# A change to a kernel

A Trainium2 kernel in raw Bass. Each change is traced through the code before it is run; then its result is given, and at the end why.

## The inputs

From the reference program:

~~~python
kernel_name = 'mk_adj_ffn_d1_adj_r2_1a12fd'
~~~

The reference program's inputs, by name, type and shape:

~~~text
x: float32 [1354, 256]
adj: int32 [1354, 1354]
L0_gnn_W_self: float32 [256, 256]
L0_gnn_b_self: float32 [256]
L0_gnn_W_nb: float32 [256, 256]
L0_gnn_b_nb: float32 [256]
L0_gnn_W_comb: float32 [512, 256]
L0_gnn_b_comb: float32 [256]
L0_ffn_positions: float32 [128, 256]
L0_ffn_scales: float32 [128]
L0_ffn_value_weight: float32 [128, 256, 256]
L0_ffn_out_W: float32 [256, 256]
L0_ffn_out_b: float32 [256]
~~~

## The kernel

This version passes the check below. Parts that the changes do not touch are left out, as marked.

~~~python
from contextlib import ExitStack
import concourse.bass as bass
from concourse import mybir
F32 = mybir.dt.float32
F32R = mybir.dt.float32r
BF16 = mybir.dt.bfloat16
I32 = mybir.dt.int32
ALU = mybir.AluOpType
ACT = mybir.ActivationFunctionType
P = 128
EPS = 1e-5
SOFTEN = 0.1
LOWEST = -3.0e38
PAIR = 2
# ... lines 15 to 21 stand in the diff
MASKS_MADE_AT = (6, 8, 12)
MASKS_AT = (8, 10)
A11, A12, A21, A22, S1, S2, S3, S4 = range(8)
B11, B12, B21, B22, T1, T2, T3, T4 = range(8)
# ... lines 26 to 28 left out
def gnn_ffn(nc, x, adj, W_self, b_self, W_nb, b_nb, W_comb, b_comb,
            positions, scales, value_weight, out_W, out_b, out):
    T, D = x.shape
    N = value_weight.shape[0]
    K = D // P
    TILES = -(-T // P)
    FULL = T // P
    TAIL = T - FULL * P
    LAST = TILES - 1
    CHUNKS = N // PAIR
    FINAL = CHUNKS - 1
    assert D == 2 * P and N == P and TAIL and TILES == PLAIN + 2 * SETS and CHUNKS % 2 == 0
    def rows(t):
        return P if t < FULL else TAIL
# ... lines 43 to 47 left out
    with ctx:
        def sb(name, shape, dt=F32):
            return ctx.enter_context(nc.sbuf_tensor(name, shape, dt))
        def sem(name):
            return ctx.enter_context(nc.semaphore(name))
# ... lines 53 to 55 left out
        PLAIN_AT = SETS * 8 * P
        t_hi = sb("t_hi", [P, PLAIN_AT + PLAIN * D], F32R)
        t_lo = sb("t_lo", [P, PLAIN_AT + PLAIN * D], F32R)
        y_hi = sb("y_hi", [P, TILES, D + 2], F32R)
        y_lo = sb("y_lo", [P, TILES, D], F32R)
        adj_sb = sb("adj_sb", [P, ADJ_RING, T], I32)
        mask = sb("mask", [P, 2, TILES * P], BF16)
        maskT = sb("maskT", [P, 2, TILES, P], F32R)
        attn = sb("attn", [P, TILES, N])
        attn_cur = sb("attn_cur", [P, 2, TILES, PAIR])
# ... lines 66 to 75 left out
        xs = early[:, 6 * D:10 * D].rearrange("p (t k c) -> p t k c", t=4, k=K)
# ... lines 77 to 82 left out
        scales_bc = sb("scales_bc", [P, N])
# ... lines 84 to 86 left out
        posT = sb("posT", [P, K, N])
        posT_sq = sb("posT_sq", [P, K, N])
        pos_norm = sb("pos_norm", [P, N])
# ... lines 90 to 93 left out
        ones = sb("ones", [P, P])
        eps = sb("eps", [P, 1])
        stats = sb("stats", [P, TILES, 6])
        mv = sb("mv", [P, TILES, 2])
        std = sb("std", [P, TILES])
        rstd = sb("rstd", [P, TILES])
        shift = sb("shift", [P, TILES])
# ... lines 101 to 106 stand in the diff
        xT_hi = t_hi[:, 0:K * T].rearrange("p (k t) -> p k t", k=K)
        xT_lo = t_lo[:, 0:K * T].rearrange("p (k t) -> p k t", k=K)
        v_hi = [v_hi0[:], flat(y_hi)[:, 0:16 * P].rearrange("p (b n c) -> p b n c", b=8, n=PAIR)]
        v_lo = [v_lo0[:], flat(y_lo)[:, 0:16 * P].rearrange("p (b n c) -> p b n c", b=8, n=PAIR)]
        scaled = [adj_sb[:, t, 0:PAIR * D].bitcast(F32).rearrange("p (n d) -> p n d", n=PAIR) for t in range(PLAIN)]
        set_acc = [[flat(skip if q < 2 else normed)[:, (2 * (q % 2) + h) * FRONT * P:(2 * (q % 2) + h + 1) * FRONT * P]
                    .rearrange("p (b c) -> p b c", b=FRONT) for h in range(2)] for q in range(SETS)]
# ... lines 114 to 125 left out
        adj_in = [sem(f"adj_in{r}") for r in range(ADJ_RING)]
        v_in = [sem(f"v_in{b}") for b in range(2)]
# ... lines 128 to 132 left out
        weights_dve = sem("weights_dve")
# ... lines 134 to 146 left out
        mask_made = sem("mask_made")
        mask_turned = sem("mask_turned")
# ... lines 149 to 152 left out
        std2 = sem("std2")
        scale2 = sem("scale2")
# ... lines 155 to 157 left out
        xT2_hi = sem("xT2_hi")
        xT2_lo = sem("xT2_lo")
        s_mixed = sem("s_mixed")
        s_hi_made = sem("s_hi_made")
        pair_made = sem("pair_made")
        cross = sem("cross")
# ... lines 164 to 169 stand in the diff
        z_norm_made = sem("z_norm_made")
        residual_made = sem("residual_made")
        v_mixed = sem("v_mixed")
        v_hi_raw = sem("v_hi_raw")
        v_hi_mix = sem("v_hi_mix")
        v_made = sem("v_made")
        attn_cur_made = sem("attn_cur_made")
        set_front = sem("set_front")
        set_done = sem("set_done")
        set_half = sem("set_half")
        set_added = sem("set_added")
        plain_done = sem("plain_done")
        plain_scaled = sem("plain_scaled")
        plain_added = sem("plain_added")
# ... lines 184 to 201 left out
        turn2_bank = [bank[4 + t % 2] for t in range(LAST)] + [bank[7]]
        CROSS = K * P
# ... lines 204 to 219 left out
        def t_tile(t):
            at = PLAIN_AT + t * D if t < PLAIN else ((t - PLAIN) // 2 * 8 + (t - PLAIN) % 2 * 2) * P
            return slice(at, at + D)
# ... lines 223 to 236 left out
        def _(sp):
            for dst, src, signal in (
# ... lines 239 to 250 left out
                sp.dma_start(dst, src).then_inc(signal, 16)
            for i in range(TILES):
                if i >= ADJ_RING:
                    sp.wait_ge(mask_made, i - ADJ_RING + 1)
                sp.dma_start(adj_sb[0:rows(i), i % ADJ_RING, :], adj[tok(i), :]).then_inc(adj_in[i % ADJ_RING], 16)
                if i < 2:
                    sp.dma_start(v_raw[:, i], V_v[:, i * PAIR:(i + 1) * PAIR]).then_inc(v_in[i], 16)
                if i == 1:
                    sp.dma_start(w_out[:], out_W.rearrange("(b p) d -> p b d", p=P)).then_inc(rest_in, 16)
                    sp.dma_start(b_out_bc[:], out_b.partition_broadcast(P)).then_inc(rest_in, 16)
                    sp.dma_start(scales_bc[:], scales.partition_broadcast(P)).then_inc(rest_in, 16)
            with nc.Fori(0, CHUNKS // 2 - 1, engines=[mybir.EngineType.SP]) as i:
                for b in range(2):
                    sp.wait_ge(v_made, i * 2 + (b + 1))
                    sp.dma_start(v_raw[:, b], V_v[:, bass.ds(i * (2 * PAIR) + (2 + b) * PAIR, PAIR)])\
                      .then_inc(v_in[b], 16)
            for j, (t, _) in enumerate(ENDS):
                sp.wait_ge(result_made, j + 1)
                sp.dma_start(out[tok(t), :], result[j % RESULTS][0:rows(t)]).then_inc(stored[j % RESULTS], 16)
# ... lines 270 to 272 left out
        def _(pool):
            steps = [0]
            def then(ins):
                steps[0] += 1
                ins.then_inc(pool_step, 1)
                pool.wait_ge(pool_step, steps[0])
            nc.gpsimd.memset(ident[:], 0.0).then_inc(consts_step, 1)
            nc.gpsimd.memset(ident16[:], 0.0).then_inc(consts_step, 1)
            nc.gpsimd.memset(ones[:], 1.0).then_inc(consts_made, 1)
            nc.gpsimd.memset(eps[:], EPS).then_inc(consts_made, 1)
            nc.gpsimd.memset(mv[:, LAST], 0.0).then_inc(consts_made, 1)
# ... lines 284 to 287 left out
            nc.gpsimd.memset(mask[:, :, T:], 0.0).then_inc(consts_made, 1)
            nc.gpsimd.memset(attn[:, LAST, :], 0.0).then_inc(consts_made, 1)
            nc.gpsimd.memset(normed[:, LAST, :], 0.0).then_inc(consts_step, 1)
            nc.gpsimd.memset(y_hi[:, :, D:D + 1].bitcast(F32), 1.0).then_inc(consts_made, 1)
            nc.gpsimd.memset(y_hi[:, :, D + 1:D + 2].bitcast(F32), 0.0).then_inc(consts_made, 1)
            for t in range(TILES):
# ... lines 294 to 297 left out
                nc.gpsimd.tensor_scalar(normed[0:r, t], x_sb[0:r, t], rstd[0:r, t:t + 1], shift[0:r, t:t + 1],
                                        ALU.mult, ALU.add).then_inc(norm1, 1)
            raw_block = lambda b, j: v_raw[:, b, :, j * P:(j + 1) * P]
            def mix_experts(c):
                b = c % 2
                if c:
                    pool.wait_ge(v_made, c)
                nc.gpsimd.tensor_tensor(v_mix[:, 2], raw_block(b, B22), raw_block(b, B12), ALU.subtract)
                then(nc.gpsimd.tensor_tensor(v_mix[:, 0], raw_block(b, B12), raw_block(b, B11), ALU.subtract))
                then(nc.gpsimd.tensor_tensor(v_mix[:, 1], raw_block(b, B22), v_mix[:, 0], ALU.subtract))
                nc.gpsimd.tensor_tensor(v_mix[:, 3], v_mix[:, 1], raw_block(b, B21), ALU.subtract).then_inc(v_mixed, 1)
            def low_raw(b):
                nc.gpsimd.tensor_tensor(v_lo[b][:, 0:4].rearrange("p j n c -> p n j c"),
                                        v_raw[:, b].rearrange("p n (j c) -> p n j c", j=4),
                                        v_hi[b][:, 0:4].bitcast(F32).rearrange("p j n c -> p n j c"), ALU.subtract)
            def low_mix(b):
                nc.gpsimd.tensor_tensor(v_lo[b][:, 4:8], v_mix[:], v_hi[b][:, 4:8].bitcast(F32), ALU.subtract)\
                  .then_inc(v_made, 1)
            def add_plain(t):
                return nc.gpsimd.tensor_tensor(plain_acc[:, t], plain_acc[:, t], scaled[t], ALU.add)
            def mix_tokens(q):
# ... lines 319 to 322 left out
                a1, a2 = xs[:, t1 % 4], xs[:, t2 % 4]
                nc.gpsimd.tensor_tensor(s_mix[:, 2], a1[:, 0], a2[:, 0], ALU.subtract)
                then(nc.gpsimd.tensor_tensor(s_mix[:, 0], a2[:, 0], a2[:, 1], ALU.add))
                then(nc.gpsimd.tensor_tensor(s_mix[:, 1], s_mix[:, 0], a1[:, 0], ALU.subtract))
                nc.gpsimd.tensor_tensor(s_mix[:, 3], a1[:, 1], s_mix[:, 1], ALU.subtract).then_inc(s_mixed, 1)
            def low_tokens(q):
                pool.wait_ge(s_hi_made, q + 1)
# ... lines 330 to 371 stand in the diff
            low_tokens(SETS - 1)
            pool.wait_ge(v_hi_mix, 2)
# ... lines 374 to 388 stand in the diff
                    pool.wait_ge(v_in[1 - b], i * 16 + (16, 32)[b])
                    pool.wait_ge(v_made, i * 2 + (b + 1))
                    nc.gpsimd.tensor_tensor(v_mix[:, 2], raw_block(1 - b, B22), raw_block(1 - b, B12), ALU.subtract)
                    nc.gpsimd.tensor_tensor(v_mix[:, 0], raw_block(1 - b, B12), raw_block(1 - b, B11), ALU.subtract)\
                      .then_inc(pool_step, 1)
                    pool.wait_ge(pool_step, i * 4 + (base - 4 + 2 * b + 1))
                    nc.gpsimd.tensor_tensor(v_mix[:, 1], raw_block(1 - b, B22), v_mix[:, 0], ALU.subtract)\
                      .then_inc(pool_step, 1)
# ... lines 397 to 428 stand in the diff
                then(add_plain(t))
                nc.gpsimd.tensor_tensor(plain_acc[:, t, 0], plain_acc[:, t, 0], plain_acc[:, t, 1], ALU.add)\
                  .then_inc(sum_pool, 1)
            def end_pair(q):
                pool.wait_ge(set_added, FINAL * SETS + q + 1)
                add = lambda o, a, b, op=ALU.add: nc.gpsimd.tensor_tensor(o, a, b, op)
# ... lines 435 to 437 left out
                then(add(f[:, low:low + 2], f[:, low:low + 2], f[:, high:high + 2]))
                then(add(f[:, at[2]], f[:, at[2]], f[:, at[4]]))
                add(f[:, at[1]], f[:, at[1]], f[:, at[2]]).then_inc(sum_pool, 1)
# ... lines 441 to 444 left out
                add(g[:, at[2]], g[:, at[2]], g[:, at[5]], ALU.subtract).then_inc(sum_pool, 1)
# ... lines 446 to 451 left out
        def _(act):
            def deviations(g):
                act.wait_ge(moments1, groups[g].stop)
                nc.scalar.activation(std[:, groups[g]], mv[:, groups[g], 1], ACT.Sqrt, bias=eps[:]).then_inc(std1, 1)
            def high_raw(b):
                nc.scalar.activation(v_hi[b][:, 0:4].rearrange("p j n c -> p n j c"),
                                     v_raw[:, b].rearrange("p n (j c) -> p n j c", j=4), ACT.Copy).then_inc(v_hi_raw, 1)
            def high_mix(b):
                nc.scalar.activation(v_hi[b][:, 4:8], v_mix[:], ACT.Copy).then_inc(v_hi_mix, 1)
# ... lines 461 to 481 left out
            nc.scalar.activation(posT_sq[:], pos_ps, ACT.Square, scale=D ** -0.5).then_inc(weights_act, 1)
            nc.scalar.activation(posT[:], pos_ps, ACT.Copy, scale=-2.0 / D).then_inc(weights_act, 1)
            def evacuate_mask(i):
                act.wait_ge(mask_turned, i + 1)
# ... lines 486 to 492 left out
            for t in range(2, TILES + 2):
# ... lines 494 to 500 left out
                nc.scalar.activation(y_hi[0:r, u, 0:D], proj_bank[u % 4][0:r, D:2 * D], ACT.Copy)\
                  .then_inc(y_hi_made, 1)
                if t in MASKS_AT:
                    evacuate_mask(MASKS_AT.index(t))
                if t == 7:
                    act.wait_ge(v_in[0], 16)
                    high_raw(0)
                if t == 11:
                    act.wait_ge(v_mixed, 1)
                    high_mix(0)
            def turned_tokens(t):
# ... lines 512 to 517 stand in the diff
                nc.scalar.activation(xs[:, t % 4], src.rearrange("p (k c) -> p k c", k=K), ACT.Copy)\
                  .then_inc(xs_made, 1)
                nc.scalar.activation(t_hi[:, t_tile(t)], src, ACT.Copy).then_inc(xT2_hi, 1)
            def high_mixed_tokens(q):
                act.wait_ge(s_mixed, q + 1)
                nc.scalar.activation(t_hi[:, (q * 8 + 4) * P:(q * 8 + 8) * P], s_mix.rearrange("p b c -> p (b c)"),
                                     ACT.Copy).then_inc(s_hi_made, 1)
            def distances(t):
# ... lines 526 to 534 stand in the diff
                r = rows(t)
                act.wait_ge(total_inv, t + 1)
                nc.scalar.activation(attn[0:r, t], attn[0:r, t], ACT.Copy, scale=total[0:r, t:t + 1])\
                  .then_inc(attn_made, 1)
            def scale_plain(to, t, cols):
                src = plain_bank.rearrange("p (j n c) -> p n j c", j=2, n=PAIR)
                for e in range(PAIR):
                    last = nc.scalar.activation(to[:, e].rearrange("p (j c) -> p j c", j=2), src[:, e], ACT.Copy,
                                                scale=cols(e))
                last.then_inc(plain_scaled, 1)
            def first_plain(t):
                act.wait_ge(plain_done, t + 1)
                act.wait_ge(attn_made, t + 1)
                scale_plain(plain_acc[:, t], t, lambda e: attn[:, t, e:e + 1])
            for s in range(TILES):
                if s + 2 < TILES:
                    evacuate_mask(s + 2)
                if s >= 1:
# ... lines 553 to 560 stand in the diff
                act.wait_ge(scale2, s + 1)
                nc.scalar.activation(normed[0:r, s], x_sb[0:r, s], ACT.Identity, scale=rstd[0:r, s:s + 1],
                                     bias=shift[0:r, s:s + 1]).then_inc(norm2, 1)
                if s == 1:
                    act.wait_ge(weights_turned, 4)
# ... lines 566 to 644 stand in the diff
                if j >= 2:
                    act.wait_ge(o_mult, j - 1)
                nc.scalar.activation(oT[:, j % 2, :, 0:r], halves(end_bank[j % 3], r), ACT.Copy).then_inc(oT_made, 1)
        @block.vector
        def _(dve):
            steps = [0]
            def then(ins):
                steps[0] += 1
                ins.then_inc(dve_step, 1)
                dve.wait_ge(dve_step, steps[0])
            def moments(g):
                for t in range(TILES)[groups[g]]:
                    r = rows(t)
                    last = nc.vector.bn_stats(stats[0:r, t], x_sb[0:r, t])
                then(last)
                for t in range(TILES)[groups[g]]:
                    r = rows(t)
                    nc.vector.bn_aggr(mv[0:r, t], stats[0:r, t]).then_inc(moments1, 1)
            def scaling(g):
                dve.wait_ge(std1, g + 1)
                then(nc.vector.reciprocal(rstd[:, groups[g]], std[:, groups[g]]))
                nc.vector.scalar_tensor_tensor(shift[:, groups[g]], mv[:, groups[g], 0], -1.0, rstd[:, groups[g]],
                                               ALU.mult, ALU.mult).then_inc(scale1, 1)
# ... lines 668 to 676 left out
            for w in range(2):
                dve.wait_ge(weights_act, 3 + w)
                nc.vector.tensor_tensor(w12_lo[:, :, w * D:(w + 1) * D],
                                        w12_bank[w].rearrange("p (k n) -> p k n", k=K),
                                        w12_hi[:, :, w * D:(w + 1) * D].bitcast(F32), ALU.subtract)\
                  .then_inc(weights_dve, 1)
            def low_tokens1(t):
                dve.wait_ge(xT1_hi, t + 1)
                nc.vector.tensor_tensor(xT_lo[:, :, tok(t)], halves(turn1_bank[t % 2], rows(t)),
                                        xT_hi[:, :, tok(t)].bitcast(F32), ALU.subtract).then_inc(xT1_lo, 1)
            for t in range(2):
                low_tokens1(t)
            dve.wait_ge(x_in[1], 16)
            moments(1)
            dve.wait_ge(weights_mult, 3)
            dve.wait_ge(b_comb_in, 16)
# ... lines 693 to 698 stand in the diff
                r = rows(i)
                nc.vector.tensor_scalar(mask[0:r, i % 2, 0:T], adj_sb[0:r, i % ADJ_RING, :], 0.0, None, ALU.is_gt)\
                  .then_inc(mask_made, 1)
            for t in range(2, TILES + 2):
# ... lines 703 to 707 left out
                r = rows(u)
# ... lines 709 to 734 left out
            def ramp_set(n):
                q, c = RAMP[n]
                dve.wait_ge(attn_made, tiles_of(q)[1] + 1)
                add_set(q, n, lambda r, t, e: attn[0:r, t, c * PAIR + e:c * PAIR + e + 1], clear=(c == 0))
            def invert_total(t):
# ... lines 740 to 766 stand in the diff
                dve.wait_ge(agg, s + 1)
                then(nc.vector.tensor_scalar(rdeg[0:r, s, 0:1], agg_bank[s % 2][0:r, D:D + 1], 1.0, None, ALU.max))
                then(nc.vector.reciprocal(rdeg[0:r, s, 1:2], rdeg[0:r, s, 0:1]))
                nc.vector.scalar_tensor_tensor(skip[0:r, s], agg_bank[s % 2][0:r, 0:D], rdeg[0:r, s, 1:2],
                                               skip[0:r, s], ALU.mult, ALU.add).then_inc(agg_read, 1)
                dve.wait_ge(agg_read, s + 1)
                then(nc.vector.scalar_tensor_tensor(x_sb[0:r, s], skip[0:r, s], 0.0, x_sb[0:r, s],
                                                    ALU.max, ALU.add))
                then(nc.vector.bn_stats(stats[0:r, s], x_sb[0:r, s]))
                nc.vector.bn_aggr(mv[0:r, s], stats[0:r, s]).then_inc(moments2, 1)
# ... lines 777 to 802 stand in the diff
            invert_total(8)
            interactions(9)
            ramp_set(1)
            squares(10)
            ramp_set(2)
            interactions(10)
            ramp_set(3)
            invert_total(9)
            invert_total(10)
            for n in range(4, 8):
                ramp_set(n)
            with nc.Fori(1, CHUNKS // 2 - 1, engines=[mybir.EngineType.DVE], hint_back_edge=True) as i:
                for b in range(2):
                    dve.wait_ge(attn_cur_made, i * 2 + (b - 1))
                    for q in range(SETS):
                        add_set(q, i * (2 * SETS) + (b * SETS + q), lambda r, t, e: attn_cur[0:r, b, t, e:e + 1])
            dve.wait_ge(attn_cur_made, FINAL - 2)
            for q in range(SETS):
                add_set(q, (FINAL - 1) * SETS + q, lambda r, t, e: attn_cur[0:r, 0, t, e:e + 1])
            def end_pair(q):
                add = lambda o, a, b, op=ALU.add: nc.vector.tensor_tensor(o, a, b, op)
                dve.wait_ge(set_added, FINAL * SETS + q + 1)
                f, g = set_acc[q]
                at, to = FIRST[q % 2], SECOND[q % 2]
                low, high = min(at[0], at[1]), min(at[2], at[3])
                add(g[:, to[2]], g[:, to[2]], g[:, to[4]])
                then(add(f[:, low:low + 2], f[:, low:low + 2], f[:, high:high + 2]))
                add(g[:, to[2]], g[:, to[2]], g[:, to[6]])
                then(add(f[:, at[2]], f[:, at[2]], f[:, at[4]]))
                then(add(g[:, to[3]], g[:, to[3]], g[:, to[2]]))
                add(f[:, at[1]], f[:, at[1]], f[:, at[2]]).then_inc(sum_dve, 1)
                add(g[:, to[2]], g[:, to[2]], g[:, to[5]], ALU.subtract).then_inc(sum_dve, 1)
            def finish(j):
                t = ENDS[j][0]
                r = rows(t)
                dve.wait_ge(o_mult, j + 1)
                dve.wait_ge(residual_made, t + 1)
                if j >= RESULTS:
                    dve.wait_ge(stored[j % RESULTS], 16 * (j // RESULTS))
                nc.vector.tensor_tensor(result[j % RESULTS][0:r], end_bank[j % 3][0:r, D:2 * D], x_sb[0:r, t], ALU.add)\
                  .then_inc(result_made, 1)
            dve.wait_ge(attn_cur_made, FINAL - 1)
            for q in range(SETS):
                add_set(q, FINAL * SETS + q, lambda r, t, e: attn_cur[0:r, 1, t, e:e + 1])
                if q == SETS - 2:
                    end_pair(q)
            finish(0)
            finish(1)
            end_pair(SETS - 1)
# ... lines 852 to 854 left out
        def _(pe):
            pe.wait_ge(consts_made, 4)
            for _ in range(WARMING):
                nc.tensor.matmul(bank[7][:, 0:P], ones[:], ones[:], start=True, stop=True)
            for w, (src, arrived) in enumerate(((w_self, w_self_in), (w_nb, w_nb_in))):
                pe.wait_ge(arrived, 16)
                for ko in range(K):
                    for kd in range(K):
                        at = (ko * K + kd) * P
                        last = nc.tensor.transpose(wT_bank[w][:, at:at + P], src[:, kd, ko::K], ident[:])
                last.then_inc(weights_turned, 1)
            for w in range(2):
                pe.wait_ge(w_comb_in[w], 16)
                pe.wait_ge(weights_act, w + 1)
                for kd in range(K):
                    for ko in range(K):
                        last = nc.tensor.matmul(w12_bank[w][:, kd * D:(kd + 1) * D], wT[:, w, ko, kd],
                                                w_comb[:, w, ko], start=(ko == 0), stop=(ko == K - 1))
                last.then_inc(weights_mult, 1)
            def turn_tokens(t, r, dst, signal):
                for k in range(K):
                    last = nc.tensor.transpose(dst[:, k * P:k * P + r], normed[0:r, t, k::K], ident[0:r, 0:r])
                last.then_inc(signal, 1)
# ... lines 878 to 881 left out
            for w in range(2):
                for k in range(K):
                    last = nc.tensor.matmul(bias_bank[:, 0:D], b_rep[:, w, k], w_comb[:, w, k],
                                            start=(w == k == 0), stop=(w == 1 and k == K - 1))
            last.then_inc(weights_mult, 1)
            pe.wait_ge(pos_in, 16)
            for k in range(K):
                last = nc.tensor.transpose(pos_bank[:, k * N:(k + 1) * N], pos[:, k::K], ident[:])
            last.then_inc(weights_turned, 1)
            def turn_mask(i):
                r = rows(i)
                pe.wait_ge(mask_made, i + 1)
                if i >= 1:
                    pe.wait_ge(maskT_made, 2 * i)
                for j in range(TILES):
                    dst = mask_banks[j // 8].bitcast(BF16)
                    at = (j % 8) * P
                    last = nc.tensor.transpose(dst[:, at:at + r], mask[0:r, i % 2, j * P:(j + 1) * P],
                                               ident16[0:r, 0:r])
                last.then_inc(mask_turned, 1)
            for t in range(2, TILES + 2):
                u = t - 2
                r = rows(u)
                if u < 2:
                    pe.wait_ge(weights_dve, 2)
# ... lines 907 to 913 left out
                for k in range(K):
                    dst, hi, lo = proj_bank[u % 4][0:r, :], xT_hi[:, k, tok(u)], xT_lo[:, k, tok(u)]
                    nc.tensor.matmul(dst, hi, w12_hi[:, k], start=(k == 0), stop=False)
                    nc.tensor.matmul(dst, hi, w12_lo[:, k], start=False, stop=False)
                    last = nc.tensor.matmul(dst, lo, w12_hi[:, k], start=False, stop=(k == K - 1))
                last.then_inc(proj, 1)
                if t < TILES:
                    pe.wait_ge(norm1, t + 1)
                    pe.wait_ge(xT1_lo, t - 1)
                    turn_tokens(t, rows(t), turn1_bank[t % 2], turned1)
                if t in MASKS_AT:
# ... lines 925 to 941 stand in the diff
            def plain_products(t, b, ks=range(K)):
                for k in ks:
                    hi, lo = t_hi[:, t_plain(t, k)], t_lo[:, t_plain(t, k)]
                    vh = v_hi[b][:, 2 * k:2 * k + 2].rearrange("p j n c -> p (j n c)")
# ... lines 946 to 948 left out
                    last = nc.tensor.matmul(plain_bank, lo, vh, start=False, stop=(k == K - 1))
                if k == K - 1:
                    last.then_inc(plain_done, 1)
            def set_products(q, b, added):
                if added is not None:
                    pe.wait_ge(set_added, added - 1)
                for j, (a, v) in enumerate(PRODUCTS):
# ... lines 956 to 960 left out
                    dst = block_at(q, j)
                    nc.tensor.matmul(dst, hi, vh, start=True, stop=False)
                    nc.tensor.matmul(dst, hi, vl, start=False, stop=False)
                    last = nc.tensor.matmul(dst, lo, vh, start=False, stop=True)
                    if j == len(PRODUCTS) - 2:
                        last.then_inc(set_front, 1)
                last.then_inc(set_done, 1)
            for s in range(TILES):
                r = rows(s)
# ... lines 970 to 974 left out
                for j in range(TILES):
                    c = rows(j)
                    if s == 0:
                        pe.wait_ge(y_made, j + 1)
                    nc.tensor.matmul(agg_bank[s % 2][0:r, 0:D + 2], maskT[0:c, s % 2, j, 0:r], y_hi[0:c, j],
                                     start=(j == 0), stop=False)
# ... lines 981 to 986 stand in the diff
                    for k in range(K):
# ... lines 988 to 995 stand in the diff
                    pe.wait_ge(rest_in, 16 * REST_LOADS)
                    pe.wait_ge(weights_dve, 3)
                    for k in range(K):
                        for b in range(K):
                            at = (k * K + b) * P
                            last = nc.tensor.transpose(out_w_bank[:, at:at + P], w_out[:, b, k * P:(k + 1) * P], ident[:])
                    last.then_inc(weights_turned, 1)
                if s >= 8:
                    pe.wait_ge(v_made, 1)
                    pe.wait_ge(xT2_lo, s - 7)
                    if s == 8:
                        pe.wait_ge(weights_act, 7)
                    else:
                        pe.wait_ge(plain_scaled, s - 8)
                    plain_products(s - 8, 0)
            def ramp_set(n):
# ... lines 1012 to 1014 left out
                pe.wait_ge(xT2_lo, tiles_of(q)[1] + 1)
                if n == 0:
                    pe.wait_ge(agg_read, TILES)
                elif n == 1:
                    pe.wait_ge(dist2, LAST)
                    pe.wait_ge(xT2_lo, LAST)
                set_products(q, c, n if n else None)
            def ramp_plain(t):
                if t == 0:
                    pe.wait_ge(dist2, TILES)
                else:
                    pe.wait_ge(plain_scaled, PLAIN + t)
# ... lines 1027 to 1041 left out
            def chunk_products(b, made, sets, plains):
                pe.wait_ge(v_made, made)
                for q in range(SETS):
                    set_products(q, b, sets + q)
                    if q < PLAIN:
                        pe.wait_ge(plain_scaled, plains + q)
# ... lines 1048 to 1056 left out
            def turn_sums(j):
                t, sums = ENDS[j]
                r = rows(t)
                if j == 0:
                    pe.wait_ge(set_added, FINAL * SETS + 3)
# ... lines 1062 to 1067 left out
                for k in range(K):
                    last = nc.tensor.transpose(end_bank[j % 3][:, k * P:k * P + r], sums[k][0:r], ident[0:r, 0:r])
                last.then_inc(o_turned, 1)
            def project_out(j):
                r = rows(ENDS[j][0])
                pe.wait_ge(oT_made, j + 1)
                for k in range(K):
                    last = nc.tensor.matmul(end_bank[j % 3][0:r, D:2 * D], oT[:, j % 2, k, 0:r], woT[:, k],
                                            start=(k == 0), stop=(k == K - 1))
                last.then_inc(o_mult, 1)
# ... lines 1078 to 1100 left out
~~~

## The check

Each version is built for the chip and then run in the instruction-level simulator with its race detector on. The run must end, and the outputs must be finite and agree with the reference within bounds. A version can fail by a data race, a semaphore race, a deadlock, NaN or inf, wrong values, a read of memory that it has not written, or a refusal by the build. The simulator fills memory that was never written with NaN and refuses most reads of bytes that still belong to an earlier tile.

## Change 1, to the kernel above

~~~diff
--- before.py
+++ after.py
@@ -15,7 +15,7 @@
 PLAIN = 3
 SETS = 4
 ADJ_RING = 3
-POOL_MASKS = 5
+POOL_MASK = 3
 WARMING = 4
 REST_LOADS = 3
 GROUP = 4
@@ -101,6 +101,7 @@
         z_norm = sb("z_norm", [P, TILES])
         rdeg = sb("rdeg", [P, TILES, 2])
         neg_max = sb("neg_max", [P, TILES])
+        peak = sb("peak", [P, TILES])
         total = sb("total", [P, TILES])
         oT = sb("oT", [P, 2, K, P])
         flat = lambda tensor: tensor[:].rearrange("p t d -> p (t d)")
@@ -164,6 +165,7 @@
         dist2 = sem("dist2")
         dist = sem("dist")
         inter = sem("inter")
+        negated = sem("negated")
         exped = sem("exped")
         total_inv = sem("total_inv")
         attn_made = sem("attn_made")
@@ -330,42 +332,42 @@
                 at = slice((q * 8 + 4) * P, (q * 8 + 8) * P)
                 nc.gpsimd.tensor_tensor(t_lo[:, at], s_mix.rearrange("p b c -> p (b c)"), t_hi[:, at].bitcast(F32),
                                         ALU.subtract).then_inc(pair_made, 1)
+            def low_turned(t):
+                pool.wait_ge(xT2_hi, t + 1)
+                nc.gpsimd.tensor_tensor(t_lo[:, t_tile(t)], xs[:, t % 4].rearrange("p k c -> p (k c)"),
+                                        t_hi[:, t_tile(t)].bitcast(F32), ALU.subtract).then_inc(xT2_lo, 1)
             def residual(t):
                 r = rows(t)
                 pool.wait_ge(norm2, t + 1)
                 nc.gpsimd.tensor_tensor(x_sb[0:r, t], x_sb[0:r, t], b_out_bc[0:r, :], ALU.add)\
                   .then_inc(residual_made, 1)
-            def make_mask(i):
-                pool.wait_ge(adj_in[i % ADJ_RING], 16 * (i // ADJ_RING + 1))
-                if i >= 2:
-                    pool.wait_ge(mask_turned, i - 1)
-                r = rows(i)
-                nc.gpsimd.tensor_scalar(mask[0:r, i % 2, 0:T], adj_sb[0:r, i % ADJ_RING, :], 0.0, None, ALU.is_gt)\
-                  .then_inc(mask_made, 1)
             pool.wait_ge(v_in[0], 16)
             mix_experts(0)
             pool.wait_ge(v_hi_raw, 1)
             low_raw(0)
             pool.wait_ge(v_hi_mix, 1)
             low_mix(0)
+            pool.wait_ge(adj_in[POOL_MASK % ADJ_RING], 16 * (POOL_MASK // ADJ_RING + 1))
+            pool.wait_ge(mask_turned, POOL_MASK - 1)
+            pool.wait_ge(mask_made, POOL_MASK)
+            nc.gpsimd.tensor_scalar(mask[:, POOL_MASK % 2, 0:T], adj_sb[:, POOL_MASK % ADJ_RING, :], 0.0, None,
+                                    ALU.is_gt).then_inc(mask_made, 1)
             pool.wait_ge(rest_in, 16 * REST_LOADS)
-            pool.wait_ge(mask_made, POOL_MASKS)
             for s in range(TILES):
                 r = rows(s)
-                if POOL_MASKS <= s + 3 < TILES:
-                    make_mask(s + 3)
+                if s >= 1:
+                    low_turned(s - 1)
                 if s in (6, 8, 10):
                     low_tokens((s - 6) // 2)
                 if s in (5, 7, 9):
                     mix_tokens((s - 5) // 2)
-                if s >= 8:
-                    for t in range((s - 8) * 3, (s - 8) * 3 + 3):
-                        residual(t)
+                if s == LAST:
+                    pool.wait_ge(v_in[1], 16)
+                    mix_experts(1)
                 pool.wait_ge(scale2, s + 1)
                 nc.gpsimd.tensor_scalar(z_norm[0:r, s:s + 1], mv[0:r, s, 1:2], rstd[0:r, s:s + 1], rstd[0:r, s:s + 1],
                                         ALU.mult, ALU.mult).then_inc(z_norm_made, 1)
-            pool.wait_ge(v_in[1], 16)
-            mix_experts(1)
+            low_turned(LAST)
             mix_tokens(SETS - 1)
             pool.wait_ge(v_hi_raw, 2)
             low_raw(1)
@@ -374,15 +376,17 @@
             low_mix(1)
             pool.wait_ge(v_in[0], 32)
             mix_experts(2)
-            for t in (0, 1):
+            for t in range(4):
+                residual(t)
+            pool.wait_ge(v_hi_raw, 3)
+            low_raw(0)
+            pool.wait_ge(v_hi_mix, 3)
+            low_mix(0)
+            for t in range(2):
                 pool.wait_ge(plain_scaled, PLAIN + t + 1)
                 add_plain(t).then_inc(plain_added, 1)
-            pool.wait_ge(v_hi_raw, 3)
-            low_raw(0)
-            pool.wait_ge(plain_scaled, 2 * PLAIN)
-            add_plain(2).then_inc(plain_added, 1)
-            pool.wait_ge(v_hi_mix, 3)
-            low_mix(0)
+            for t in range(4, LAST - 1):
+                residual(t)
             base = steps[0]
             with nc.Fori(1, CHUNKS // 2 - 1, engines=[mybir.EngineType.Pool]) as i:
                 for b in range(2):
@@ -397,32 +401,34 @@
                     pool.wait_ge(pool_step, i * 4 + (base - 4 + 2 * b + 2))
                     nc.gpsimd.tensor_tensor(v_mix[:, 3], v_mix[:, 1], raw_block(1 - b, B21), ALU.subtract)\
                       .then_inc(v_mixed, 1)
+                    pool.wait_ge(plain_scaled, i * (2 * PLAIN) + b * PLAIN)
+                    pool.wait_ge(plain_added, i * (2 * PLAIN) + ((b - 1) * PLAIN - 1))
+                    add_plain(2).then_inc(plain_added, 1)
                     pool.wait_ge(v_hi_raw, i * 2 + (b + 2))
                     low_raw(1 - b)
-                    pool.wait_ge(plain_scaled, i * (2 * PLAIN) + (b * PLAIN + 1))
-                    pool.wait_ge(plain_added, i * (2 * PLAIN) + (b - 1) * PLAIN)
-                    add_plain(0).then_inc(plain_added, 1)
                     pool.wait_ge(v_hi_mix, i * 2 + (b + 2))
                     low_mix(1 - b)
-                    for t in (1, 2):
+                    for t in (0, 1):
                         pool.wait_ge(plain_scaled, i * (2 * PLAIN) + (b * PLAIN + t + 1))
                         add_plain(t).then_inc(plain_added, 1)
             steps[0] = base + 4 * (CHUNKS // 2 - 2)
             c = FINAL - 1
             pool.wait_ge(v_in[1], 8 * CHUNKS)
             mix_experts(FINAL)
+            pool.wait_ge(plain_scaled, c * PLAIN)
+            pool.wait_ge(plain_added, (c - 1) * PLAIN - 1)
+            add_plain(2).then_inc(plain_added, 1)
             pool.wait_ge(v_hi_raw, c + 2)
             low_raw(1)
-            pool.wait_ge(plain_scaled, c * PLAIN + 1)
-            pool.wait_ge(plain_added, (c - 1) * PLAIN)
-            add_plain(0).then_inc(plain_added, 1)
             pool.wait_ge(v_hi_mix, c + 2)
             low_mix(1)
-            for t in (1, 2):
+            for t in (0, 1):
                 pool.wait_ge(plain_scaled, c * PLAIN + t + 1)
                 add_plain(t).then_inc(plain_added, 1)
             residual(LAST - 1)
             residual(LAST)
+            pool.wait_ge(plain_scaled, FINAL * PLAIN)
+            add_plain(2).then_inc(plain_added, 1)
             def end_plain(t):
                 pool.wait_ge(plain_scaled, FINAL * PLAIN + t + 1)
                 pool.wait_ge(plain_added, (FINAL - 2) * PLAIN + t + 1)
@@ -512,6 +518,7 @@
                 act.wait_ge(turned2, t + 1)
                 if t >= 4:
                     act.wait_ge(cross, t - 3)
+                    act.wait_ge(xT2_lo, t - 3)
                 if t - 4 >= PLAIN:
                     act.wait_ge(s_mixed, (t - 4 - PLAIN) // 2 + 1)
                 src = turn2_bank[t][:, 0:K * P]
@@ -526,9 +533,15 @@
                 r = rows(t)
                 act.wait_ge(dist2, t + 1)
                 nc.scalar.activation(attn[0:r, t], attn[0:r, t], ACT.Sqrt, scale=float(D)).then_inc(dist, 1)
-            def exponents(t):
-                r = rows(t)
-                act.wait_ge(inter, t + 1)
+            def exponents(a, b):
+                r = rows(b - 1)
+                act.wait_ge(inter, b)
+                nc.scalar.activation(neg_max[0:r, a:b], peak[0:r, a:b], ACT.Copy, scale=-1.0).then_inc(negated, 1)
+                act.wait_ge(negated, (3, 7, 9, 10, 11).index(b) + 1)
+                for t in range(a, b):
+                    exponent(t)
+            def exponent(t):
+                r = rows(t)
                 nc.scalar.activation(attn[0:r, t], attn[0:r, t], ACT.Exp, bias=neg_max[0:r, t:t + 1],
                                      accum_out=total[0:r, t:t + 1]).then_inc(exped, 1)
             def weights(t):
@@ -553,8 +566,8 @@
                     turned_tokens(s - 1)
                 if s in (6, 8, 10):
                     high_mixed_tokens((s - 6) // 2)
-                if s >= 3:
-                    distances(s - 3)
+                if s >= 2:
+                    distances(s - 2)
                 r = rows(s)
                 act.wait_ge(moments2, s + 1)
                 nc.scalar.activation(std[0:r, s:s + 1], mv[0:r, s, 1:2], ACT.Sqrt, bias=eps[0:r]).then_inc(std2, 1)
@@ -566,79 +579,94 @@
                     nc.scalar.activation(woT[:], out_w_bank.rearrange("p (k n) -> p k n", k=K), ACT.Copy)\
                       .then_inc(weights_act, 1)
                 if s == 6:
-                    for t in range(3):
-                        exponents(t)
+                    exponents(0, 3)
                 if s == 7:
                     for t in range(3):
                         weights(t)
                 if s == 9:
-                    for t in range(3, 7):
-                        exponents(t)
+                    exponents(3, 7)
                 if s == 10:
                     for t in range(3, 7):
                         weights(t)
                 if s >= 8:
                     first_plain(s - 8)
-            turned_tokens(LAST)
-            distances(8)
-            distances(9)
             act.wait_ge(v_in[1], 16)
             act.wait_ge(agg, TILES)
             high_raw(1)
             act.wait_ge(v_mixed, 2)
             high_mix(1)
-            exponents(7)
-            exponents(8)
-            high_mixed_tokens(SETS - 1)
+            distances(9)
+            exponents(7, 9)
+            turned_tokens(LAST)
             weights(7)
             weights(8)
+            high_mixed_tokens(SETS - 1)
             distances(10)
-            exponents(9)
-            exponents(10)
+            exponents(9, 10)
+            exponents(10, 11)
             weights(9)
             weights(10)
             def current(b, at):
                 nc.scalar.activation(attn_cur[:, b], attn[:, :, at], ACT.Copy).then_inc(attn_cur_made, 1)
-            for t in range(PLAIN):
+            for t in range(2):
                 act.wait_ge(plain_done, PLAIN + t + 1)
                 scale_plain(scaled[t], t, lambda e: attn[:, t, PAIR + e:PAIR + e + 1])
-                if t == 1:
+                if t == 0:
                     act.wait_ge(v_in[0], 32)
                     act.wait_ge(set_done, RAMP.index((3, 0)) + 1)
                     high_raw(0)
-            act.wait_ge(v_mixed, 3)
-            high_mix(0)
+                    act.wait_ge(v_mixed, 3)
+                    high_mix(0)
             act.wait_ge(attn_made, TILES)
+            current(1, slice(PAIR, 2 * PAIR))
             current(0, slice(2 * PAIR, 3 * PAIR))
             with nc.Fori(1, CHUNKS // 2 - 1, engines=[mybir.EngineType.Activation]) as i:
                 for b in range(2):
+                    act.wait_ge(plain_done, i * (2 * PLAIN) + b * PLAIN)
+                    act.wait_ge(attn_cur_made, i * 2 + (b - 1))
+                    if b == 1:
+                        act.wait_ge(plain_added, i * (2 * PLAIN) + (b - 2) * PLAIN)
+                    scale_plain(scaled[2], 2, lambda e: attn_cur[:, 1 - b, 2, e:e + 1])
                     act.wait_ge(v_in[1 - b], i * 16 + (16, 32)[b])
                     act.wait_ge(set_done, i * (2 * SETS) + b * SETS)
                     high_raw(1 - b)
                     act.wait_ge(v_mixed, i * 2 + (b + 2))
                     high_mix(1 - b)
+                    act.wait_ge(plain_done, i * (2 * PLAIN) + (b * PLAIN + 1))
+                    act.wait_ge(attn_cur_made, i * 2 + b)
+                    act.wait_ge(plain_added, i * (2 * PLAIN) + ((b - 2) * PLAIN + 1))
+                    scale_plain(scaled[0], 0, lambda e: attn_cur[:, b, 0, e:e + 1])
                     act.wait_ge(set_added, i * (2 * SETS) + b * SETS)
+                    act.wait_ge(plain_scaled, i * (2 * PLAIN) + b * PLAIN)
                     current(1 - b, bass.ds(i * (2 * PAIR) + (b + 1) * PAIR, PAIR))
-                    act.wait_ge(attn_cur_made, i * 2 + (b - 1))
-                    for t in range(PLAIN):
-                        act.wait_ge(plain_done, i * (2 * PLAIN) + (b * PLAIN + t + 1))
-                        act.wait_ge(plain_added, i * (2 * PLAIN) + ((b - 2) * PLAIN + t + 1))
-                        scale_plain(scaled[t], t, lambda e: attn_cur[:, b, t, e:e + 1])
+                    act.wait_ge(plain_done, i * (2 * PLAIN) + (b * PLAIN + 2))
+                    act.wait_ge(plain_added, i * (2 * PLAIN) + ((b - 2) * PLAIN + 2))
+                    scale_plain(scaled[1], 1, lambda e: attn_cur[:, b, 1, e:e + 1])
             for c in (FINAL - 1, FINAL):
                 b = c % 2
+                act.wait_ge(plain_done, c * PLAIN)
+                act.wait_ge(plain_added, (c - 2) * PLAIN)
+                scale_plain(scaled[2], 2, lambda e: attn_cur[:, 1 - b, 2, e:e + 1])
                 if c < FINAL:
                     act.wait_ge(v_in[1], 8 * CHUNKS)
                     act.wait_ge(set_done, c * SETS)
                     high_raw(1)
                     act.wait_ge(v_mixed, c + 2)
                     high_mix(1)
+                act.wait_ge(attn_cur_made, c)
+                act.wait_ge(plain_done, c * PLAIN + 1)
+                act.wait_ge(plain_added, (c - 2) * PLAIN + 1)
+                scale_plain(scaled[0], 0, lambda e: attn_cur[:, b, 0, e:e + 1])
+                if c < FINAL:
                     act.wait_ge(set_added, c * SETS)
+                    act.wait_ge(plain_scaled, c * PLAIN)
                     current(1, slice(FINAL * PAIR, N))
-                act.wait_ge(attn_cur_made, c - 1)
-                for t in range(PLAIN):
-                    act.wait_ge(plain_done, c * PLAIN + t + 1)
-                    act.wait_ge(plain_added, (c - 2) * PLAIN + t + 1)
-                    scale_plain(scaled[t], t, lambda e: attn_cur[:, b, t, e:e + 1])
+                act.wait_ge(plain_done, c * PLAIN + 2)
+                act.wait_ge(plain_added, (c - 2) * PLAIN + 2)
+                scale_plain(scaled[1], 1, lambda e: attn_cur[:, b, 1, e:e + 1])
+            act.wait_ge(plain_done, CHUNKS * PLAIN)
+            act.wait_ge(plain_added, FINAL * PLAIN - PLAIN)
+            scale_plain(scaled[2], 2, lambda e: attn_cur[:, 1, 2, e:e + 1])
             for j, (t, _) in enumerate(ENDS):
                 r = rows(t)
                 act.wait_ge(o_turned, j + 1)
@@ -693,6 +721,8 @@
             then(nc.vector.tensor_tensor(bias_bc[:], bias_bank[:, 0:D], b_comb_bc[:], ALU.add))
             scaling(1)
             def make_mask(i):
+                if i > POOL_MASK:
+                    dve.wait_ge(mask_made, POOL_MASK + 1)
                 dve.wait_ge(adj_in[i % ADJ_RING], 16 * (i // ADJ_RING + 1))
                 if i >= 2:
                     dve.wait_ge(mask_turned, i - 1)
@@ -740,27 +770,20 @@
                 r = rows(t)
                 dve.wait_ge(exped, t + 1)
                 nc.vector.reciprocal(total[0:r, t:t + 1], total[0:r, t:t + 1]).then_inc(total_inv, 1)
-            def low_turned(t):
-                dve.wait_ge(xT2_hi, t + 1)
-                nc.vector.tensor_tensor(t_lo[:, t_tile(t)], turn2_bank[t][:, 0:K * P],
-                                        t_hi[:, t_tile(t)].bitcast(F32), ALU.subtract).then_inc(xT2_lo, 1)
             def squares(t):
                 r = rows(t)
                 dve.wait_ge(z_norm_made, t + 1)
                 dve.wait_ge(cross, t + 1)
-                then(nc.vector.scalar_tensor_tensor(attn[0:r, t], turn2_bank[t][0:r, CROSS:CROSS + N],
-                                                    z_norm[0:r, t:t + 1], pos_norm[0:r, :], ALU.add, ALU.add))
-                nc.vector.tensor_scalar(attn[0:r, t], attn[0:r, t], 0.0, None, ALU.max).then_inc(dist2, 1)
+                nc.vector.tensor_scalar(attn[0:r, t], turn2_bank[t][0:r, CROSS:CROSS + N], z_norm[0:r, t:t + 1], 0.0,
+                                        ALU.add, ALU.max).then_inc(dist2, 1)
             def interactions(t):
                 r = rows(t)
                 dve.wait_ge(dist, t + 1)
                 then(nc.vector.tensor_scalar(attn[0:r, t], attn[0:r, t], SOFTEN, None, ALU.add))
                 then(nc.vector.reciprocal(attn[0:r, t], attn[0:r, t]))
-                then(nc.vector.tensor_tensor_reduce(out=attn[0:r, t], in0=attn[0:r, t], in1=scales_bc[0:r, :],
-                                                    scale=1.0, scalar=LOWEST, op0=ALU.mult, op1=ALU.max,
-                                                    accum_out=neg_max[0:r, t:t + 1]))
-                nc.vector.tensor_scalar(neg_max[0:r, t:t + 1], neg_max[0:r, t:t + 1], -1.0, None, ALU.mult)\
-                  .then_inc(inter, 1)
+                nc.vector.tensor_tensor_reduce(out=attn[0:r, t], in0=attn[0:r, t], in1=scales_bc[0:r, :], scale=1.0,
+                                               scalar=LOWEST, op0=ALU.mult, op1=ALU.max,
+                                               accum_out=peak[0:r, t:t + 1]).then_inc(inter, 1)
             dve.wait_ge(rest_in, 16 * REST_LOADS)
             for s in range(TILES):
                 r = rows(s)
@@ -777,26 +800,23 @@
                 if s == 0:
                     dve.wait_ge(weights_mult, 4)
                     nc.vector.tensor_copy(pos_norm[:], pos_bank[:, 0:N]).then_inc(weights_dve, 1)
-                if s >= 1:
-                    low_turned(s - 1)
-                dve.wait_ge(std2, s + 1)
-                then(nc.vector.reciprocal(rstd[0:r, s:s + 1], std[0:r, s:s + 1]))
-                nc.vector.scalar_tensor_tensor(shift[0:r, s:s + 1], mv[0:r, s, 0:1], -1.0, rstd[0:r, s:s + 1],
-                                               ALU.mult, ALU.mult).then_inc(scale2, 1)
-                if s + 3 < POOL_MASKS:
-                    make_mask(s + 3)
+                if s >= 2:
+                    squares(s - 2)
                 if s >= 3:
                     interactions(s - 3)
-                if s >= 2:
-                    squares(s - 2)
+                if s + 4 < TILES:
+                    make_mask(s + 4)
                 if s == 7:
                     for t in range(3):
                         invert_total(t)
                 if s == 10:
                     for t in range(3, 7):
                         invert_total(t)
+                dve.wait_ge(std2, s + 1)
+                then(nc.vector.reciprocal(rstd[0:r, s:s + 1], std[0:r, s:s + 1]))
+                nc.vector.scalar_tensor_tensor(shift[0:r, s:s + 1], mv[0:r, s, 0:1], -1.0, rstd[0:r, s:s + 1],
+                                               ALU.mult, ALU.mult).then_inc(scale2, 1)
             squares(9)
-            low_turned(LAST)
             interactions(8)
             ramp_set(0)
             invert_total(7)
@@ -925,17 +945,17 @@
                     turn_mask(MASKS_AT.index(t))
             def cross_products(t):
                 r = rows(t)
-                pe.wait_ge(xT2_lo, t + 1)
+                pe.wait_ge(xT2_hi, t + 1)
+                dst = turn2_bank[t][0:r, CROSS:CROSS + N]
+                nc.tensor.matmul(dst, ones[0:1, 0:r], pos_norm[0:1, :], start=True, stop=False)
                 for k in range(K):
-                    last = nc.tensor.matmul(turn2_bank[t][0:r, CROSS:CROSS + N], xs[:, t % 4, k, 0:r], posT[:, k],
-                                            start=(k == 0), stop=(k == K - 1))
+                    last = nc.tensor.matmul(dst, xs[:, t % 4, k, 0:r], posT[:, k], start=False, stop=(k == K - 1))
                 last.then_inc(cross, 1)
             def turn_tile(t):
                 pe.wait_ge(norm2, t + 1)
                 if t < LAST:
                     if t >= 2:
                         pe.wait_ge(dist2, t - 1)
-                        pe.wait_ge(xT2_lo, t - 1)
                 else:
                     pe.wait_ge(plain_scaled, PLAIN)
                 turn_tokens(t, P, turn2_bank[t], turned2)
@@ -981,6 +1001,10 @@
                     last = nc.tensor.matmul(agg_bank[s % 2][0:r, 0:D], maskT[0:c, s % 2, j, 0:r], y_lo[0:c, j],
                                             start=False, stop=(j == LAST))
                 last.then_inc(agg, 1)
+                if s >= 2:
+                    if s == 2:
+                        pe.wait_ge(weights_dve, 3)
+                    cross_products(s - 2)
                 if s + 2 < TILES:
                     turn_mask(s + 2)
                 if s == 0:
@@ -988,8 +1012,6 @@
                         last = nc.tensor.matmul(pos_bank[:, 0:N], ones[:], posT_sq[:, k],
                                                 start=(k == 0), stop=(k == K - 1))
                     last.then_inc(weights_mult, 1)
-                if s >= 2:
-                    cross_products(s - 2)
                 if s >= 1:
                     turn_tile(s - 1)
                 if s == 1:
~~~

### Trace

1. Hunks in order.
- `POOL_MASKS=5` becomes `POOL_MASK=3`. `peak` and the semaphore `negated` are new.
- Pool: gains `low_turned` (from `xs`) and mask 3, and loses masks 5 to 10; residuals, `mix_experts(1)` and the `add_plain` order move.
- ACT: `turned_tokens` gains an `xT2_lo` wait. `exponents(a, b)` negates `peak`. `distances` runs a tile earlier. The plain scaling lags one tile in the chunk loop, and `current(1)` is added before `current(0)`.
- DVE: `make_mask(s+4)`, one-instruction `squares`, `peak`, and scaling last in each trip.
- PE: a rank-one `pos_norm` matmul opens `cross`, `cross` waits on `xT2_hi`, and `turn_tile` loses its `xT2_lo` wait.

2. Masks. Tiles 0, 1, 2 come from `MASKS_MADE_AT`. Pool makes 3 after `mask_made`≥3, `mask_turned`≥2 and `adj_in[0]`≥32. DVE at s=0 makes 4 after `mask_made`≥4 and `mask_turned`≥3. PE turns mask 2 in its own s=0, so that value comes. At s=6 mask 10 is the last. Two engines increment `mask_made`, and `dve.wait_ge(mask_made, POOL_MASK + 1)` orders them.

3. `low_turned` on Pool touches only SBUF: `xs`, `t_hi`, `t_lo`. Can ACT overwrite `xs[:, t % 4]` too soon? At t=4 it waits `cross`≥1 and the new `xT2_lo`≥1; at t=7 also `s_mixed`≥1, which covers tiles 3 and 4. Reuse is guarded.

4. PE bank reuse. `turn_tile(2)` waits `dist2`≥1. `squares(0)` follows `cross` 1, which follows `xT2_hi` 1, and ACT was the other reader of the bank. DVE no longer reads the transpose, so the dropped wait protects nothing.

5. Cross operands. `ones[0:1, 0:r]` and `pos_norm[0:1, :]` are both F32 in SBUF with one contraction row. `pos_norm` is the third `weights_dve` increment, and PE waits for 3 at s=2. `start=True` opens the group and the K matmuls follow with `start=False`. `squares` then adds `z_norm` and clamps at 0, the same sum as before.

6. `peak`. `inter`≥3, 7, 9, 10, 11 match the groups, and `negated` reaches 1 to 5 by the index of `b`. The tail tile 10 has its own group with `r`=TAIL. Each exponent reads a negated column after its wait.

7. Loop order at s=10. DVE `squares(8)` needs `cross` 9 from PE's s=10, which needs `xT2_hi` 9 from ACT's s=9. ACT's `distances(8)` needs `dist2` 9, issued before DVE's `std2` wait. DVE's `invert_total(3..6)` needs `exped` 7 from ACT's s=9. After the loop, ACT's `v_mixed`≥2 is met by Pool's `mix_experts(1)` in s=LAST. No cycle in the printed lines.

8. Ramp. ACT waits `set_done`≥`RAMP.index((3, 0)) + 1` after only one scaling (`plain_scaled` 4), where previously two came first. If PE issued plain tile 2 before that set it would stall at `plain_scaled`≥5. The PE ramp order is left out, so this stays open.

9. Residuals: tiles 0-3, 4-8, 9 and 10 cover all 11. `add_plain` counts: 1 and 2 in the prologue, then in trip i=1, b=0, `plain_scaled`≥6, `plain_added`≥2, and tile 2 makes 3. The counts agree.

10. `attn_cur_made`. Before the change `current(0, ...)` alone preceded the loop and gave 1. Now:
`current(1, slice(PAIR, 2 * PAIR))` gives 1,
`current(0, slice(2 * PAIR, 3 * PAIR))` gives 2.
ACT's trip i=1, b=0 reads slot 1 for the lagging tile after ≥1, and slot 0 after `attn_cur_made`≥`i * 2 + b`=2. ACT's waits were renumbered.

11. Was DVE renumbered? Its loop, outside every hunk, still has `dve.wait_ge(attn_cur_made, i * 2 + (b - 1))`. At i=1, b=0 this is 1, followed by `add_set` reading `attn_cur[0:r, b, t, e:e + 1]` with b=0. Value 1 now means slot 1 is written; slot 0 is written by the next ACT instruction, which reports 2.

12. Does another chain cover slot 0? The product for chunk 2, set 0 needs `v_made`≥3. That follows `v_hi_mix` 3, from ACT's `high_mix(0)`, issued before both `current` calls. PE calls `set_products(q, b, sets + q)` before `pe.wait_ge(plain_scaled, plains + q)`, so set 0 does not pass through `plain_scaled` 6, the first value ACT produces after slot 0. Earlier plain waits reach 5 at most, also before `current`. DVE's ramp waits on `attn_made`, earlier still. Nothing orders the slot 0 write with DVE's set 0 reads.

13. Later trips. For chunk 3, DVE waits 2 but needs 3. PE's chunk 2 tile 2 waits `plain_scaled` 8, produced by ACT after `current(1 - b, ...)`, and chunk 3's products follow on PE. So a chain through set completion covers chunk 3, and only chunk 2's start is bare.

14. `scaled[2]` reuse. ACT waits `plain_added` only `if b == 1`. At i=1, b=1 it needs the chunk 1 add, value 3, and waits 6-3=3. At i=2, b=0 it overwrites chunk 2's values, whose add is number 6. ACT's last wait was 6-3+2=5. `plain_done`≥12 rests on PE chunk 3, which needs `v_made` 4, raised by Pool in i=1, b=0, before add 6. `v_mixed` 5 is also before add 6. So Pool's read of `scaled[2]` and ACT's write are unordered: a second race.

15. Other tail counts. For c=FINAL-1, ACT waits `plain_added`≥(c-2)*3 before `scaled[2]`, where chunk c-2's third add is (c-3)*3+3=(c-2)*3. That agrees, and confirms that the same wait is needed at b=0.

16. Ranking. DVE's read of `attn_cur` slot 0 in trip 1 is met first and lacks an ordering on every schedule; it might also surface as a read of unwritten bytes if DVE starts early enough. The `scaled[2]` overwrite follows in trip 2. The hidden PE ramp order leaves a small chance of a stall. The forecast is a data race on `attn_cur`.

Verdict before the run: it fails with a data race (chance of passing: 4 in 100).

### Result

The version failed with a data race.

~~~text
RaceCondition: Single-core race (core 0)
READ(attn_cur) without proper synchronization with prior op WRITE(attn_cur) which is Activation instruction #159, but this READ is only synchronized with Activation instructions through #158.
Prior Instruction I-799 : ACT Activation out=[dt.float32@attn_cur_set:[[44, 128], [1, 22]]] in=[dt.float32@attn_set+4:[[1408, 128], [128, 11], [1, 2]], 0, 1, 0] func=ActivationFunctionType.Copy  update:S[attn_cur_made]++1
Current Instruction I-1509 : DVE TensorScalarPtr wait:S[set_front]>=R[DVE_tmp_1506] out=[dt.float32@skip_set:[[2816, 128], [1, 640]]] in=[dt.float32@ps_set:[[4096, 128], [256, 5], [1, 128]], dt.float32@attn_cur_set+6:[[44, 128], [1, 1]], dt.float32@skip_set:[[2816, 128], [1, 640]]] op0=AluOpType.mult reverse0=False op1=AluOpType.add reverse1=False apply_transpose=False is_tensor_scalar_addr=False is_scalar_tensor_tensor=True is_tensor_tensor_scan=False negate_second_output=False  update:S[set_half]++1
~~~

## Trying a fix

Steps 10 to 12 found it: ACT #159 is `current(0, ...)`, value 2; DVE, ordered only through #158, reads slot 0 at `attn_cur_set+6`, tile 3. Each DVE wait, tail included, needs one count more. Step 14's unguarded `scaled[2]` overwrite at b=0 needs a wait too.

~~~diff
--- before.py
+++ after.py
@@ -625,6 +625,5 @@
                     act.wait_ge(plain_done, i * (2 * PLAIN) + b * PLAIN)
                     act.wait_ge(attn_cur_made, i * 2 + (b - 1))
-                    if b == 1:
-                        act.wait_ge(plain_added, i * (2 * PLAIN) + (b - 2) * PLAIN)
+                    act.wait_ge(plain_added, i * (2 * PLAIN) + ((b - 2) * PLAIN + 1))
                     scale_plain(scaled[2], 2, lambda e: attn_cur[:, 1 - b, 2, e:e + 1])
                     act.wait_ge(v_in[1 - b], i * 16 + (16, 32)[b])
@@ -834,8 +833,8 @@
             with nc.Fori(1, CHUNKS // 2 - 1, engines=[mybir.EngineType.DVE], hint_back_edge=True) as i:
                 for b in range(2):
-                    dve.wait_ge(attn_cur_made, i * 2 + (b - 1))
+                    dve.wait_ge(attn_cur_made, i * 2 + b)
                     for q in range(SETS):
                         add_set(q, i * (2 * SETS) + (b * SETS + q), lambda r, t, e: attn_cur[0:r, b, t, e:e + 1])
-            dve.wait_ge(attn_cur_made, FINAL - 2)
+            dve.wait_ge(attn_cur_made, FINAL - 1)
             for q in range(SETS):
                 add_set(q, (FINAL - 1) * SETS + q, lambda r, t, e: attn_cur[0:r, 0, t, e:e + 1])
@@ -862,5 +861,5 @@
                 nc.vector.tensor_tensor(result[j % RESULTS][0:r], end_bank[j % 3][0:r, D:2 * D], x_sb[0:r, t], ALU.add)\
                   .then_inc(result_made, 1)
-            dve.wait_ge(attn_cur_made, FINAL - 1)
+            dve.wait_ge(attn_cur_made, FINAL)
             for q in range(SETS):
                 add_set(q, FINAL * SETS + q, lambda r, t, e: attn_cur[0:r, 1, t, e:e + 1])
~~~

Chunk c now waits `attn_cur_made`≥c on DVE, up to FINAL, the total ACT produces. Before `scaled[2]` is rewritten ACT waits `plain_added`≥3(c-2)+1, one past the needed add, so the first trip waits 1 and not 0. Pool reaches that add from scalings ACT has already issued, so no cycle appears. The run has shown nothing past trip 1; left-out PE lines and the tail carry the remaining risk. Chance of passing: 85 in 100.

The patched version passed the check.

The run confirms that the patched version is race-free and ends with right values in the simulator; it was not run on a chip. The DVE waits match the counts of the copies, so they cure the fault and keep the change. The `scaled[2]` wait asks for one add more than the overwrite needs, (c-2)*3+1 for (c-2)*3. That hunk was not tested alone, so its need rests on the count in step 14 and not on a run.

## Why change 1 failed

Where one engine's compute instructions alone raise a semaphore, a wait for a count proves only the increments up to that count, in the order in which the engine issues them. The rule comes from the code and the message. Before the change no copy into slot 1 came first, so the same DVE line did cover slot 0.

The second race has its own rule: before ACT rewrites `scaled[2]` it needs Pool's add of the values it replaces, number (c-2)*3 in the half-trip of chunk c, where ACT writes the values of chunk c-1 over those of chunk c-2. Before the change all of ACT's `scaled` waits in the loop were unconditional.

On a chip, the Trainium skill's architecture overview says that engines run in parallel and order only through semaphores, so DVE could read slot 0 before it is written if ACT lags. Not run.

The trace in hindsight. The forecast was right. Steps 10 to 12 decided it: the shifted count, the unchanged DVE wait, and no other chain to slot 0.

Step 14's second race recounts: at i=2, b=0 ACT needs `plain_added` 6 and had waited for 5. No run shows it, since the failing run stopped earlier and the patch mended both at once. The patched version waits for 7 there.

Step 8's doubt about the ramp is settled by the passing run, which got through the ramp without a stall.

Step 13 rests on left-out lines for the arguments of `chunk_products`. Its claim that chunk 3 was covered before the patch was not tested, since the check stopped at chunk 2; in the patched version DVE waits for the right count there as well.

To carry over. When a change adds or moves an increment of a counting semaphore, recount what each value means and check every engine that waits on it, those outside the diff included. Here ACT's waits were renumbered and DVE's were not.
